# A change to a kernel

A Trainium2 kernel in Tile. Each change is traced through the code before it is run; then its result is given, and at the end why.

## The inputs

From the reference program:

~~~python
kernel_name = 'mk_prb_d1_jaxref_r4_d96c4e'
~~~

The reference program's inputs, by name, type and shape:

~~~text
L0_attn_x: float32 [8, 512, 256]
L0_attn_Wg: float32 [256, 256]
L0_attn_bg: float32 [256]
L0_attn_Wv: float32 [256, 256]
L0_attn_bv: float32 [256]
L0_attn_Wd: float32 [256, 256]
L0_attn_bd: float32 [256]
L0_ffn_Wg: float32 [8, 256]
L0_ffn_bg: float32 [8]
L0_ffn_bias: float32 [8]
L0_ffn_W1: float32 [8, 1024, 256]
L0_ffn_b1: float32 [8, 1024]
L0_ffn_W2: float32 [8, 256, 1024]
L0_ffn_b2: float32 [8, 256]
L0_ffn_Ws1: float32 [1024, 256]
L0_ffn_bs1: float32 [1024]
L0_ffn_Ws2: float32 [256, 1024]
L0_ffn_bs2: float32 [256]
~~~

## The kernel

This version passes the check below.

~~~python
from contextlib import ExitStack
import concourse.bass as bass
import concourse.tile as tile
from concourse import mybir
from concourse.masks import make_identity, make_upper_triangular
from concourse._compat import with_exitstack
F32 = mybir.dt.float32
FR = mybir.dt.float32r
I32 = mybir.dt.int32
AF = mybir.ActivationFunctionType
ALU = mybir.AluOpType
AX = mybir.AxisListType
PSUM = bass.MemoryType.PSUM
DRAM = bass.MemoryType.DRAM
P = 128
D = 256
KD = D // P
B = 8
S = 512
T = B * S
NT = T // P
TB = S // P
E = 8
H = 1024
MH = H // P
ST = 256
SH = ST // P
SHIFT = 8
NJ = 2 * T // ST + E - 1
NS = NJ * ST
NSH = T // ST
WF = 4 * H
EPS = 1e-5
N_BEFORE = 3
@with_exitstack
def scan_moe_kernel(ctx, tc, x, wa, ba, wg, gb, wcat, b2, out):
    nc = tc.nc
    cst = ctx.enter_context(tc.tile_pool(name="cst", bufs=1))
    s8 = ctx.enter_context(tc.tile_pool(name="s8", bufs=4))
    s4 = ctx.enter_context(tc.tile_pool(name="s4", bufs=15))
    s2 = ctx.enter_context(tc.tile_pool(name="s2", bufs=5))
    s1 = ctx.enter_context(tc.tile_pool(name="s1", bufs=3))
    small = ctx.enter_context(tc.tile_pool(name="small", bufs=4))
    ps_t = ctx.enter_context(tc.tile_pool(name="ps_t", bufs=2, space=PSUM))
    ps_h = ctx.enter_context(tc.tile_pool(name="ps_h", bufs=4, space=PSUM))
    ps_y = ctx.enter_context(tc.tile_pool(name="ps_y", bufs=2, space=PSUM))
    dr = ctx.enter_context(tc.tile_pool(name="dr", bufs=1, space=DRAM))
    def t8(name, tag):
        return s8.tile([P, 2, 1024], FR, tag=tag, name=name)
    def t4(name, dt=F32):
        return s4.tile([P, 1024], dt, tag="s4", name=name)
    def t2(name, dt=F32):
        return s2.tile([P, 512], dt, tag="s2", name=name)
    def tp(name):
        return ps_t.tile([P, 512], F32, tag="tp", name=name)
    def hp(name):
        return ps_h.tile([P, 512], F32, tag="hp", name=name)
    def yp(name):
        return ps_y.tile([P, 512], F32, tag="yp", name=name)
    xg = dr.tile([NS, D], F32, name="xg")
    yg = dr.tile([NS, D], F32, name="yg")
    xts = [dr.tile([P, 2, KD, ST], F32, name=f"xts{t}") for t in range(NSH)]
    def split(hl, raw, n=1024):
        nc.scalar.copy(hl[:, 0, :n], raw[:, :n])
        nc.vector.tensor_tensor(hl[:, 1, :n], raw[:, :n], hl[:, 0, :n].bitcast(F32), ALU.subtract)
    xacc = cst.tile([P, NT, D], F32, name="xacc")
    xv = x.rearrange("(i p) d -> p i d", p=P)
    def load_x(b):
        nc.sync.dma_start(xacc[:, b * TB : (b + 1) * TB, :], xv[:, b * TB : (b + 1) * TB, :])
    def load_w(name, src, half, raws):
        for c in (2 * half, 2 * half + 1):
            raw = t4(f"raw{name}_{c}")
            nc.sync.dma_start(raw, src(c * 1024, (c + 1) * 1024))
            raws[c] = raw
        if half == 0:
            b1 = small.tile([P, MH], F32, tag="b1", name=f"b1{name}")
            nc.sync.dma_start(b1, src(WF, WF + MH))
            raws["b1"] = b1
    def split_w(name, raws, c, w):
        w[c] = t8(f"w{name}_{c}", "w1" if c < 2 else "w2")
        split(w[c], raws.pop(c))
    def shared_src(a, b):
        return wcat[E, :, a:b]
    wgr = cst.tile([P, KD * E], F32, name="wgr")
    nc.scalar.dma_start(wgr, wg)
    gbr = cst.tile([P, 2, E], F32, name="gbr")
    nc.scalar.dma_start(gbr, gb.partition_broadcast(P))
    bat = cst.tile([P, 4 * KD], F32, name="bat")
    nc.scalar.dma_start(bat, ba)
    raw_s, w_s = {}, {}
    for b in range(4):
        load_x(b)
    load_w("s0", shared_src, 0, raw_s)
    for b in range(4, B):
        load_x(b)
    load_w("s0", shared_src, 1, raw_s)
    wa_raw = [t4("wa_raw0"), t4("wa_raw1")]
    for n in range(2):
        nc.sync.dma_start(wa_raw[n][:, :768], wa[:, n * 768 : (n + 1) * 768])
    epst = cst.tile([P, 1], F32, name="epst")
    nc.gpsimd.memset(epst, EPS)
    ident = cst.tile([P, P], F32, name="ident")
    make_identity(nc, ident)
    tri = cst.tile([P, P], F32, name="tri")
    make_upper_triangular(nc, tri, 1.0, diag=False)
    ones = cst.tile([P, P], F32, name="ones")
    nc.gpsimd.memset(ones, 1.0)
    iot_i = cst.tile([1, NJ], I32, name="iot_i")
    nc.gpsimd.iota(iot_i, pattern=[[1, NJ]], base=0, channel_multiplier=0)
    iot = cst.tile([1, NJ], F32, name="iot")
    wghl = cst.tile([P, 2, KD * E], FR, name="wghl")
    nc.vector.tensor_copy(wghl[:, 0], wgr)
    nc.vector.tensor_tensor(wghl[:, 1], wgr, wghl[:, 0].bitcast(F32), ALU.subtract)
    gbs = cst.tile([P, E], F32, name="gbs")
    nc.vector.tensor_tensor(gbs, gbr[:, 0], gbr[:, 1], ALU.add)
    xn, mvs, rss = [], [], []
    sps = yp("sps")
    def stats(b):
        st = small.tile([P, TB, 6], F32, tag="st", name=f"st{b}")
        mv = small.tile([P, TB, 2], F32, tag="mv", name=f"mv{b}", bufs=B)
        sd = small.tile([P, TB], F32, tag="sd", name=f"sd{b}")
        rs = small.tile([P, TB], F32, tag="rs", name=f"rs{b}", bufs=B)
        for i in range(TB):
            nc.vector.bn_stats(st[:, i], xacc[:, b * TB + i, :])
            nc.vector.bn_aggr(mv[:, i], st[:, i])
        nc.scalar.activation(sd, mv[:, :, 1], AF.Sqrt, bias=epst)
        nc.vector.reciprocal(rs, sd)
        mvs.append(mv)
        rss.append(rs)
    def norm(b):
        mv, rs = mvs[b], rss[b]
        xb = t4(f"xn{b}")
        xn.append(xb)
        for i in range(TB):
            nc.vector.tensor_scalar(
                xb[:, i * D : (i + 1) * D], xacc[:, b * TB + i, :],
                mv[:, i, 0:1], rs[:, i : i + 1], ALU.subtract, ALU.mult,
            )
        xt = t8(f"xt{b}", "w2").rearrange("p h (k t) -> p h k t", k=KD)
        for k in range(KD):
            pt = tp(f"pt{b}_{k}")
            for i in range(TB):
                nc.tensor.transpose(
                    pt[:, i * P : (i + 1) * P], xb[:, i * D + k * P : i * D + (k + 1) * P], ident
                )
            nc.scalar.copy(xt[:, 0, k], pt)
            nc.vector.tensor_tensor(xt[:, 1, k], pt, xt[:, 0, k].bitcast(F32), ALU.subtract)
        for h in range(S // ST):
            nc.sync.dma_start(
                xts[b * (S // ST) + h], xt[:, :, :, h * ST : (h + 1) * ST].bitcast(F32)
            )
        return xt
    def logits(b, xt):
        for i in range(TB):
            ti = b * TB + i
            n = 0
            for k in range(KD):
                for a, w in ((0, 0), (0, 1), (1, 0)):
                    nc.tensor.matmul(
                        sps[:, ti * E : (ti + 1) * E],
                        xt[:, a, k, i * P : (i + 1) * P],
                        wghl[:, w, k * E : (k + 1) * E],
                        start=n == 0, stop=n == 3 * KD - 1,
                    )
                    n += 1
    wts = [cst.tile([P, NT], F32, name=f"wt{k}") for k in range(2)]
    posi = [cst.tile([P, NT], I32, name=f"posi{k}") for k in range(2)]
    eidx = cst.tile([1, NJ], I32, name="eidx")
    def ie(v):
        return v.rearrange("p e i -> p i e")
    def over_e(v):
        return v[:, None, :].to_broadcast([P, E, NT])
    def over_i(v):
        return v[:, :, None].to_broadcast([P, E, NT])
    def route_choice():
        ra, rb, rc = t4("ra"), t4("rb"), t4("rc")
        def r(tl, n):
            return tl[:, n * 256 : (n + 1) * 256].rearrange("p (e i) -> p e i", e=E)
        sc, eq, m1h, m2h = (r(ra, n) for n in range(4))
        cc, s2v, mm, cs = (r(rb, n) for n in range(4))
        krank, segm = r(rc, 0), r(rc, 1)
        for e in range(E):
            nc.gpsimd.memset(krank[:, e, :], float(E - e))
        nc.gpsimd.memset(segm, 1.0)
        nc.gpsimd.memset(segm[:, :, 0:1], 0.0)
        nc.vector.tensor_tensor(
            sc, sps[:, : NT * E].rearrange("p (i e) -> p e i", e=E), over_i(gbs), ALU.add
        )
        nc.scalar.activation(sc, sc, AF.Sigmoid)
        for k, (src, hot) in enumerate(((sc, m1h), (s2v, m2h))):
            cm = small.tile([P, NT], F32, tag="cm", name=f"cm{k}")
            nc.vector.tensor_reduce(wts[k], ie(src), AX.X, ALU.max)
            nc.vector.tensor_tensor(eq, src, over_e(wts[k]), ALU.is_equal)
            nc.vector.tensor_tensor(cc, eq, krank, ALU.mult)
            nc.vector.tensor_reduce(cm, ie(cc), AX.X, ALU.max)
            nc.vector.tensor_tensor(hot, cc, over_e(cm), ALU.is_equal)
            if k == 0:
                nc.vector.scalar_tensor_tensor(s2v, hot, -2.0, sc, ALU.mult, ALU.add)
        nc.vector.tensor_tensor(mm, m1h, m2h, ALU.add)
        rsum = small.tile([P, E], F32, tag="rsum", name="rsum", bufs=1)
        nc.vector.tensor_reduce(rsum, mm, AX.X, ALU.add)
        nc.vector.tensor_tensor_scan(
            cs.rearrange("p e i -> p (e i)"), segm.rearrange("p e i -> p (e i)"),
            mm.rearrange("p e i -> p (e i)"), 0.0, ALU.mult, ALU.add,
        )
        return rc, rsum, cs, m1h, m2h, eq, cc
    def route_slots(rc, rsum, cs, m1h, m2h, pf, pr):
        pps = yp("pps")
        nc.tensor.matmul(pps[:, :E], ones, rsum, start=True, stop=True)
        nc.tensor.matmul(pps[:, E : 2 * E], tri, rsum, start=True, stop=True)
        def sm(name, dt=F32):
            return small.tile([P, E], dt, tag=name, name=name, bufs=1)
        ni, ntl, cum, base = sm("ni", I32), sm("ntl"), sm("cum"), sm("base")
        nc.vector.tensor_scalar(ni, pps[:, :E], float(ST - 1), None, ALU.add)
        nc.vector.tensor_single_scalar(ni, ni, SHIFT, ALU.logical_shift_right)
        nc.vector.tensor_copy(ntl, ni)
        nc.vector.tensor_tensor_scan(cum, ones[:, :E], ntl, 0.0, ALU.mult, ALU.add)
        nc.vector.tensor_tensor(base, cum, ntl, ALU.subtract)
        nc.vector.tensor_scalar(base, base, float(ST), -1.0, ALU.mult, ALU.add)
        nc.vector.tensor_tensor(base, base, pps[:, E : 2 * E], ALU.add)
        nc.vector.tensor_tensor(pf, cs, over_i(base), ALU.add)
        for k, hot in enumerate((m1h, m2h)):
            psf = small.tile([P, NT], F32, tag="cm", name=f"psf{k}")
            nc.vector.tensor_tensor(pr, pf, hot, ALU.mult)
            nc.vector.tensor_reduce(psf, ie(pr), AX.X, ALU.add)
            nc.vector.tensor_copy(posi[k], psf)
        ec = rc[0:1, 512 : 512 + NJ * E].rearrange("p (j e) -> p j e", e=E)
        nc.vector.tensor_copy(iot, iot_i)
        nc.vector.tensor_tensor(
            ec, iot[:, :, None].to_broadcast([1, NJ, E]),
            cum[0:1, None, :].to_broadcast([1, NJ, E]), ALU.is_ge,
        )
        ef = small.tile([1, NJ], F32, tag="ef", name="ef", bufs=1)
        nc.vector.tensor_reduce(ef, ec, AX.X, ALU.add)
        nc.vector.tensor_scalar(eidx, ef, float(E - 1), None, ALU.min)
        for ti in range(NT):
            for k in range(2):
                ins = nc.gpsimd.indirect_dma_start(
                    out=xg, out_offset=bass.IndirectOffsetOnAxis(ap=posi[k][:, ti : ti + 1], axis=0),
                    in_=xn[ti // TB][:, (ti % TB) * D : (ti % TB + 1) * D], in_offset=None,
                    bounds_check=NS - 1,
                ).ins
                tc.declare_no_dep(ins, group="scatter", reason="slots are distinct")
                tc.add_to_no_dep_group("scatter", ins)
    war = []
    def wa_hl(w, a, k, et):
        o = (w * KD + k) * D + et * P
        return war[o // 768][:, a, o % 768 : o % 768 + P]
    def attn_x(b):
        xt = t8(f"xa{b}", "hh").rearrange("p h (k t) -> p h k t", k=KD)
        for h in range(S // ST):
            nc.sync.dma_start(
                xt[:, :, :, h * ST : (h + 1) * ST].bitcast(F32), xts[b * (S // ST) + h]
            )
        return xt
    def attn_mm(b, xt):
        hs = []
        for et in range(KD):
            act = []
            for w, fn in enumerate((AF.Sigmoid, AF.Tanh, AF.Sigmoid)):
                ph = hp(f"pa{b}_{et}_{w}")
                n = 0
                for k in range(KD):
                    for a, wl in ((0, 0), (1, 0), (0, 1)):
                        nc.tensor.matmul(
                            ph, wa_hl(w, wl, k, et), xt[:, a, k], start=n == 0, stop=n == 3 * KD - 1
                        )
                        n += 1
                sa = t2(f"sa{b}_{et}_{w}")
                nc.scalar.activation(sa, ph, fn, bias=bat[:, w * KD + et : w * KD + et + 1])
                act.append(sa)
            g, v, d = act
            nc.vector.tensor_tensor(g, g, v, ALU.mult)
            nc.vector.tensor_scalar(d, d, 0.998, 0.001, ALU.mult, ALU.add)
            nc.vector.tensor_tensor_scan(v, d, g, 0.0, ALU.mult, ALU.add)
            nc.scalar.activation(v, v, AF.Identity, bias=bat[:, 3 * KD + et : 3 * KD + et + 1])
            hs.append(v)
        return hs
    def attn_out(b, hs):
        for et in range(KD):
            pt = tp(f"ph{b}_{et}")
            for i in range(TB):
                nc.tensor.transpose(pt[:, i * P : (i + 1) * P], hs[et][:, i * P : (i + 1) * P], ident)
            xs = xacc[:, b * TB : (b + 1) * TB, et * P : (et + 1) * P]
            nc.vector.tensor_tensor(xs, pt.rearrange("p (i e) -> p i e", e=P), xs, ALU.add)
    def x_shared(t):
        xt = t4(f"xs{t}", FR)
        nc.sync.dma_start(xt.bitcast(F32), xts[t].rearrange("p h k t -> p (h k t)"))
        return xt.rearrange("p (h k t) -> p h k t", h=2, k=KD)
    def x_routed_load(j):
        xr = s2.tile([P, SH, D], F32, tag="s2", name=f"xr{j}")
        nc.sync.dma_start(xr, xg[j * ST : (j + 1) * ST, :].rearrange("(s p) d -> p s d", p=P))
        return xr
    def x_routed(j, xr):
        pt = tp(f"px{j}").rearrange("p (k t) -> p k t", k=KD)
        for k in range(KD):
            for s in range(SH):
                nc.tensor.transpose(pt[:, k, s * P : (s + 1) * P], xr[:, s, k * P : (k + 1) * P], ident)
        xt = t4(f"xe{j}", FR).rearrange("p (h k t) -> p h k t", h=2, k=KD)
        nc.scalar.copy(xt[:, 0], pt)
        nc.vector.tensor_tensor(xt[:, 1], pt, xt[:, 0].bitcast(F32), ALU.subtract)
        return xt
    def layer1(name, half, w, b1, xt):
        hf = t4(f"hf{name}_{half}")
        wv = w[half].rearrange("p h (c k f) -> p h c k f", c=2, k=KD)
        for c in range(2):
            ph = hp(f"ph{name}_{half}_{c}")
            for q in range(2):
                n = 0
                for k in range(KD):
                    for a, wl in ((0, 0), (1, 0), (0, 1)):
                        nc.tensor.matmul(
                            ph[:, q * ST : (q + 1) * ST],
                            wv[:, wl, c, k, q * P : (q + 1) * P],
                            xt[:, a, k],
                            start=n == 0, stop=n == 3 * KD - 1,
                        )
                        n += 1
                m = half * 4 + c * 2 + q
                nc.scalar.activation(
                    hf[:, (c * 2 + q) * ST : (c * 2 + q + 1) * ST],
                    ph[:, q * ST : (q + 1) * ST], AF.Gelu, bias=b1[:, m : m + 1],
                )
        hh = t8(f"hh{name}_{half}", "hh")
        if half == 0:
            nc.scalar.copy(hh[:, 0], hf)
        else:
            nc.vector.tensor_copy(hh[:, 0], hf)
        nc.vector.tensor_tensor(hh[:, 1], hf, hh[:, 0].bitcast(F32), ALU.subtract)
        return hh
    def layer2(name, w, hl):
        py = yp(f"py{name}")
        for s in range(SH):
            n = 0
            for m in range(MH):
                wv = w[2 + m // 4].rearrange("p h (m d) -> p h m d", m=4)[:, :, m % 4]
                hv = hl[m // 4].rearrange("p h (m t) -> p h m t", m=4)[:, :, m % 4]
                for a, wl in ((0, 0), (0, 1), (1, 0)):
                    nc.tensor.matmul(
                        py[:, s * D : (s + 1) * D],
                        hv[:, a, s * P : (s + 1) * P], wv[:, wl],
                        start=n == 0, stop=n == 3 * MH - 1,
                    )
                    n += 1
        return py
    def end_routed(j, py, bb):
        ys = s2.tile([P, SH, D], F32, tag="s2", name=f"ys{j}")
        nc.vector.tensor_tensor(
            ys, py.rearrange("p (s d) -> p s d", s=SH), bb[:, None, :].to_broadcast([P, SH, D]), ALU.add
        )
        nc.gpsimd.dma_start(yg[j * ST : (j + 1) * ST, :].rearrange("(s p) d -> p s d", p=P), ys)
    parts = [0] * NSH
    def part_done(t):
        parts[t] += 1
        if parts[t] == 2:
            nc.sync.dma_start(
                out[t * ST : (t + 1) * ST, :].rearrange("(s p) d -> p s d", p=P),
                xacc[:, t * SH : (t + 1) * SH, :],
            )
    def gather(t):
        yt = t4(f"yt{t}").rearrange("p (s k d) -> p s k d", s=SH, k=2)
        for s in range(SH):
            ti = t * SH + s
            for k in range(2):
                nc.gpsimd.indirect_dma_start(
                    out=yt[:, s, k, :], out_offset=None, in_=yg,
                    in_offset=bass.IndirectOffsetOnAxis(ap=posi[k][:, ti : ti + 1], axis=0),
                    bounds_check=NS - 1,
                )
        return t, yt
    def combine(t, yt):
        for s in range(SH):
            ti = t * SH + s
            for k in range(2):
                nc.vector.scalar_tensor_tensor(
                    xacc[:, ti], yt[:, s, k], wts[k][:, ti : ti + 1], xacc[:, ti], ALU.mult, ALU.add
                )
        part_done(t)
    def end_shared(t, py):
        xs = xacc[:, t * SH : (t + 1) * SH, :]
        nc.vector.tensor_tensor(xs, py.rearrange("p (s d) -> p s d", s=SH), xs, ALU.add)
        part_done(t)
    class Job:
        def __init__(self, kind, t):
            self.kind, self.t, self.name = kind, t, f"{kind}{t}"
            self.raws, self.w, self.xt, self.bb = {}, {}, None, None
            self.shares = None
        def load(self):
            if self.kind == "s":
                if self.shares is None:
                    load_w(self.name, shared_src, 0, self.raws)
                    load_w(self.name, shared_src, 1, self.raws)
                    self.b1 = self.raws.pop("b1")
                return
            ev = nc.sync.value_load(eidx[0:1, self.t : self.t + 1], min_val=0, max_val=E - 1)
            def src(a, b):
                return wcat[bass.ds(ev, 1), :, a:b].rearrange("o p f -> p (o f)")
            load_w(self.name, src, 0, self.raws)
            load_w(self.name, src, 1, self.raws)
            self.b1 = self.raws.pop("b1")
            self.bb = s1.tile([P, D], F32, tag="bb", name=f"bb{self.t}")
            nc.sync.dma_start(
                self.bb, b2[bass.ds(ev, 1), :].rearrange("o d -> (o d)").partition_broadcast(P)
            )
        def load_rows(self):
            self.rows = x_shared(self.t) if self.kind == "s" else x_routed_load(self.t)
        def split(self, c):
            if self.shares is None:
                split_w(self.name, self.raws, c, self.w)
            else:
                self.w, self.b1 = self.shares.w, self.shares.b1
        def prepare(self):
            self.xt = self.rows if self.kind == "s" else x_routed(self.t, self.rows)
        def first(self, half):
            if half == 0:
                self.hl = []
            self.hl.append(layer1(self.name, half, self.w, self.b1, self.xt))
        def second(self):
            py = layer2(self.name, self.w, self.hl)
            if self.kind == "s":
                end_shared(self.t, py)
            else:
                end_routed(self.t, py, self.bb)
    before = [Job("s", t) for t in range(N_BEFORE)]
    after = [Job("e", j) for j in range(NJ)] + [Job("s", t) for t in range(N_BEFORE, NSH)]
    for n in range(1, N_BEFORE):
        before[n].shares = before[0]
    for n in range(NJ + 1, len(after)):
        after[n].shares = after[NJ]
    def zero_rows():
        zt = t4("zt")
        nc.gpsimd.memset(zt, 0.0)
        xgz = xg.rearrange("(p r) d -> p (r d)", p=P)
        zc = NS * D // P
        for c0 in range(0, zc, 4096):
            c1 = min(c0 + 4096, zc)
            n4 = (c1 - c0) // 512
            nc.scalar.dma_start(
                xgz[:, c0:c1].rearrange("p (n f) -> p n f", f=512),
                zt[:, None, :512].to_broadcast([P, n4, 512]),
            )
    before[0].raws, before[0].b1 = raw_s, raw_s.pop("b1")
    xt = {}
    def lay(b):
        xt[b] = norm(b)
        if b > 0:
            logits(b - 1, xt.pop(b - 1))
    stats(0)
    lay(0)
    stats(1)
    before[0].load_rows()
    lay(1)
    stats(2)
    stats(3)
    before[0].split(0)
    before[0].split(1)
    lay(2)
    for b in range(4, B):
        stats(b)
    before[0].split(2)
    before[0].split(3)
    before[0].prepare()
    nb = 3
    for n, job in enumerate(before):
        job.split(0)if n else None
        job.first(0)
        job.first(1)
        upto = 3 + (n + 1) * (B - 3) // N_BEFORE
        while nb < upto:
            lay(nb)
            nb += 1
        if n == 0:
            zero_rows()
        if n + 1 < N_BEFORE:
            before[n + 1].load_rows()
            before[n + 1].prepare()
        if n > 0:
            before[n - 1].second()
    logits(B - 1, xt.pop(B - 1))
    for n in range(2):
        war.append(t8(f"war{n}", "w1"))
        split(war[n], wa_raw[n], 768)
    xa = [attn_x(0), attn_x(1)]
    before[-1].second()
    chosen = route_choice()
    pend = None
    for b in range(B):
        if b + 2 < B:
            xa.append(attn_x(b + 2))
        hs = attn_mm(b, xa[b])
        if b == 0:
            route_slots(*chosen)
        if pend is not None:
            attn_out(*pend)
        pend = (b, hs)
        if b == 4:
            after[0].load()
        if b == 6:
            after[1].load()
            after[0].split(0)
            after[0].split(2)
    after[0].load_rows()
    after[0].split(1)
    after[0].split(3)
    attn_out(*pend)
    after[0].prepare()
    after[1].load_rows()
    todo = list(range(NSH))
    got = []
    for n, job in enumerate(after):
        nxt = after[n + 1] if n + 1 < len(after) else None
        if n + 2 < len(after):
            after[n + 2].load()
            after[n + 2].load_rows()
        if nxt:
            nxt.split(0)
        job.first(0)
        if nxt:
            nxt.split(1)
        job.first(1)
        if nxt:
            nxt.prepare()
        if n > 0:
            after[n - 1].second()
        if nxt:
            nxt.split(2)
            nxt.split(3)
        if n >= NJ:
            for t, yt in got:
                combine(t, yt)
            got = [gather(t) for t in todo[:2]]
            del todo[:2]
    after[-1].second()
def kernel(**inputs):
    import numpy as np
    import concourse.bacc as bacc
    from concourse.bass_utils import run_bass_kernel_spmd as run
    a = {k: np.asarray(v) for k, v in inputs.items()}
    def kt(w):
        return w.reshape(KD, P, -1).transpose(1, 0, 2)
    arrays = {}
    arrays["x"] = a["L0_attn_x"].reshape(T, D)
    arrays["wa"] = np.concatenate(
        [kt(a[f"L0_attn_{n}"]).reshape(P, -1) for n in ("Wg", "Wv", "Wd")], axis=1
    )
    arrays["ba"] = np.concatenate(
        [a[f"L0_attn_{n}"].reshape(KD, P).T for n in ("bg", "bv", "bd")]
        + [a["L0_ffn_bs2"].reshape(KD, P).T],
        axis=1,
    )
    arrays["wg"] = kt(a["L0_ffn_Wg"].T).reshape(P, -1)
    arrays["gb"] = np.stack([a["L0_ffn_bg"], a["L0_ffn_bias"]])
    w1 = np.concatenate([a["L0_ffn_W1"], a["L0_ffn_Ws1"][None]])
    w2 = np.concatenate([a["L0_ffn_W2"], a["L0_ffn_Ws2"][None]])
    b1 = np.concatenate([a["L0_ffn_b1"], a["L0_ffn_bs1"][None]])
    w1 = w1.reshape(E + 1, 4, H // 4, KD, P).transpose(0, 4, 1, 3, 2).reshape(E + 1, P, -1)
    w2 = w2.reshape(E + 1, D, MH, P).transpose(0, 3, 2, 1).reshape(E + 1, P, -1)
    b1 = b1.reshape(E + 1, MH, P).transpose(0, 2, 1)
    arrays["wcat"] = np.concatenate([w1, w2, b1], axis=2)
    arrays["b2"] = a["L0_ffn_b2"]
    arrays = {f"in_{k}": np.ascontiguousarray(v) for k, v in arrays.items()}
    nc = bacc.Bacc("TRN2", target_bir_lowering=False, num_devices=1)
    args = [
        nc.dram_tensor(k, v.shape, mybir.dt.from_np(v.dtype), kind="ExternalInput").ap()
        for k, v in arrays.items()
    ]
    o = nc.dram_tensor("out_0", (T, D), F32, kind="ExternalOutput").ap()
    with tile.TileContext(nc) as tc:
        scan_moe_kernel(tc, *args, o)
    r = run(nc, [arrays], core_ids=[0])
    return r.results[0]["out_0"].reshape(B, S, D)
~~~

## The check

Each version is built for the chip and then run in the instruction-level simulator with its race detector on. The run must end, and the outputs must be finite and agree with the reference within bounds. A version can fail by a data race, a semaphore race, a deadlock, NaN or inf, wrong values, a read of memory that it has not written, or a refusal by the build. The simulator fills memory that was never written with NaN and refuses most reads of bytes that still belong to an earlier tile. Tile gives a tile its slot at its first write; tiles of one tag take their slots in the order in which the code first writes them, while other ready work may be reordered; a deadlock over slots is found when the kernel is built. The race detector takes semaphore waits and drains, with what follows from them, as order. Queue order serves between TensorE's matmuls and transposes, except in the row-tile case below; on another engine it does not order a compute instruction's write after an earlier compute instruction's read, whatever the distance. It also counts as data races, when nothing orders them, two engines on one PSUM bank and 32-partition quadrant, reads included; two matmuls from different row tiles of one tiling mode into one bank and quadrant; and two Pool instructions in which different Q7 cores both read or both write the same 16 partitions, the cores being counted from each operand's start partition. A wait on an engine's compute instruction covers its earlier compute instructions. Most reads of SBUF or PSUM bytes last written under another tensor's name are refused, padding included.

## Change 1, to the kernel above

~~~diff
--- before.py
+++ after.py
@@ -565,7 +565,7 @@
         for k, v in arrays.items()
     ]
     o = nc.dram_tensor("out_0", (T, D), F32, kind="ExternalOutput").ap()
-    with tile.TileContext(nc) as tc:
+    with tile.TileContext(nc, linearize=True) as tc:
         scan_moe_kernel(tc, *args, o)
     r = run(nc, [arrays], core_ids=[0])
     return r.results[0]["out_0"].reshape(B, S, D)
~~~

### Trace

1. The diff has one hunk. `tile.TileContext(nc)` becomes `tile.TileContext(nc, linearize=True)`. No shape, index, engine, bank or host array is altered. What the option can alter is the order of the traced instructions, hence every tag's slot use. Its implementation is left out. The working reading, from its name, is that instructions keep the order in which the code issues them.

2. Does any tag need work hoisted over a first write? A slot is taken at the first write and freed after the tile's last accessor. In code order, each first write must find fewer than `bufs` tiles that still have later accessors. The tags of the `s8`, `s4`, `s2`, `s1` and PSUM pools are counted below.

3. Tag `s4`, 15 slots. Six raws are written first (four `raws0_*`, two `wa_raw`). `xn0`, `xs0` and `xn1` make 9. Splits 0 and 1 leave 7, `xn2` makes 8, and splits 2 and 3 leave 6. After the `before` loop the eight `xn` stay live until the scatters. The `wa_raw` tiles end at the `war` splits, and `ra`, `rb`, `rc` make 11. After `route_slots` these go. In the main loop eight raws, one `xe`, one `hf` and later up to three `xs` and two `yt` stay below 15. This tag closes.

4. Tags `w1`, `w2` and `hh`, 4 slots each.
   - `w1`: `ws0_0`, `ws0_1`, `war0`, `war1` make 4. At b=6 the `ws0` pair is free, so `e0` fits. In the loop jobs n and n+1 hold two each.
   - `w2`: at `lay(3)` the live tiles are `xt2`, `ws0_2`, `ws0_3`, `xt3`, which is 4. `logits(2)` follows in the same `lay` and frees one. Later, `second()` of n-1 precedes `nxt.split(2)`.
   - `hh`: before `before[-1].second()`, two `hh` and `xa0`, `xa1` make 4. `xa2` comes after that call.
   
   These close.

5. PSUM. `sps` holds one `yp` slot until `route_choice`. The `py` tiles pass singly through the other slot. `pps` follows the last reader of `sps`. `tp` and `hp` tiles are evacuated right after they are filled. These close.

6. Tag `s2`, `bufs=5`. `attn_mm` writes three tiles for each `et`, by `sa = t2(...)` and the activation into it. `g` and `d` end at `tensor_tensor_scan(v, d, g, ...)`; `v` is returned in `hs`.
   - b=0: `et=0` takes 3 and leaves `v00`. `et=1` reaches 4 and leaves `v00`, `v01`. `pend` is None, so `attn_out` does not run, and `pend = (0, hs)`.
   - b=1, `et=0`: two old `v` plus three make 5, exactly full. The scan frees `g` and `d`, leaving `v00`, `v01`, `v10`.
   - b=1, `et=1`: `sa1_1_0` makes 4, `sa1_1_1` makes 5, and `sa1_1_2` needs a sixth.

7. Can something earlier free that sixth slot? `v00` and `v01` are last read by the transposes `hs[et][:, i * P : (i + 1) * P]` in `attn_out(*pend)`, which stands after `attn_mm(b, xa[b])`. `v10` is also read in a later `attn_out`. `sa1_1_0` and `sa1_1_1` wait for the scan, which needs `sa1_1_2` as `d`. In code order the write of `sa1_1_2` therefore waits for a transpose placed behind it: a cycle.

8. Does this contradict the version that passes? No. With free order, the transposes of `v00` depend only on `v00`, `ident` and a `tp` slot. They may be scheduled ahead of the activation into `sa1_1_2`, and `s2` tiles are still first written in order. The hoist resolves the sixth slot, and code order forbids it.

9. Remaining place: tag `bb`, `bufs=3`. At main-loop n=1, `after[n + 2].load()` writes `bb3` while `bb0`, `bb1`, `bb2` are live. `bb0` is read by `end_routed` in `after[n - 1].second()`, later in the same iteration. That is four tiles for three slots, a second cycle of the same kind.

10. Would the option expose a race or a wrong value? The diff adds no access, and data dependences are still derived from the same accesses. Nothing in the hunk touches arithmetic or a PSUM accumulation group.

11. Weighing: the `s2` cycle at b=1, `et=1` comes first in code order, the `bb` cycle second. Both are certain if order is kept, and slot deadlocks are found when the kernel is built. The doubt left is the unseen meaning of `linearize`: if it only chained an already chosen schedule, neither cycle would arise. The forecast is a deadlock over slots at build time, first at `sa1_1_2`.

Verdict before the run: it deadlocks (chance of passing: 9 in 100).

### Result

The version deadlocked.

~~~text
DeadlockException: Deadlock detected!
Tile sa1_1_2_1406 (needed by I-1407, InstActivation from kernel.py::270) is waiting for a slot of tag 's2' of pool 's2' (bufs=5); all of that tag's slots are held by sa0_0_1_1081, sa0_1_1_1112, sa1_0_1_1366, sa1_1_0_1388, sa1_1_1_1397.
If the tiles on a line above must be live at the same time, raise bufs= for their tag or give some of them another tag.
  line 568, in kernel: with tile.TileContext(nc, linearize=True) as tc:
~~~

## Trying a fix

Step 6 found this fault: `sa1_1_2` is the sixth `s2` tile, and the message's `sa0_0_1`, `sa0_1_1`, `sa1_0_1` are its `v00`, `v01`, `v10`. A repair must read the old pair first; step 9's `bb3` cycle needs `second()` before `load()`. Both moves take no SBUF.

~~~diff
--- before.py
+++ after.py
@@ -488,9 +488,9 @@
         if b + 2 < B:
             xa.append(attn_x(b + 2))
+        if pend is not None:
+            attn_out(*pend)
         hs = attn_mm(b, xa[b])
         if b == 0:
             route_slots(*chosen)
-        if pend is not None:
-            attn_out(*pend)
         pend = (b, hs)
         if b == 4:
@@ -510,4 +510,6 @@
     for n, job in enumerate(after):
         nxt = after[n + 1] if n + 1 < len(after) else None
+        if n > 0:
+            after[n - 1].second()
         if n + 2 < len(after):
             after[n + 2].load()
@@ -521,6 +523,4 @@
         if nxt:
             nxt.prepare()
-        if n > 0:
-            after[n - 1].second()
         if nxt:
             nxt.split(2)
~~~

With `attn_out(*pend)` first, `attn_mm` starts with no `s2` tile live and peaks at four of five. With `second()` first, `bb` peaks at three of three, and `hh` and `w2` stay within four. The last expert's rows are still written before the first gather. No buffer grows, so space is unchanged. The remaining risk is a miscounted tag or an unseen effect of `linearize`; the counts of the other tags leave it small. Chance of passing: 86 in 100.

The patched version passed the check.

The run confirms that the two moves together cure the deadlock with `linearize=True` kept; the patched version was not run on a chip. "A repair must read the old pair first" and "needs `second()` before `load()`" are too strong: more `bufs` are another way, if SBUF has room. The `second()` hunk was not tested alone. Given up in code order: matmuls issued ahead of the previous block's `attn_out` and the previous job's `second()`.

## Why change 1 failed

In a fixed order, a tile's first write must not need a slot whose last reader is issued behind it. The rule comes from the slot counts in the code, the message and the passing run; that `linearize` keeps code order is inferred from its name and borne out by the message. Before the change the same lines were protected by free reordering, which let ready transposes go ahead of the waiting activation.

On a chip. The build stops while the instructions are being ordered, so no program exists and nothing reaches a chip.

The trace in hindsight. Steps 6 and 7 decided it.

Step 2 rested on a reading of `linearize`, whose code is left out. The result supports that reading and settles the doubt in step 11 whether the option only chains a finished schedule.

Step 9's `bb` count holds in the code. That second deadlock was never shown by a run, since the build stopped at the first and the patched version moves `second()` as well.

To carry over. When a change forbids the scheduler from reordering, recount every slot tag in strict code order: a tile's first write must not need a slot whose last reader is issued later. Software-pipelined code such as `pend` with `attn_out` may depend on that reordering.
